# A change to a kernel

A Trainium2 kernel in raw Bass. Each change is traced through the code before it is run; then its result is given, and at the end why.

## The inputs

From the reference program:

~~~python
kernel_name = 'mk_adaln_d1_jaxref_r4_dd7f69'
_drawn_inputs = setup_inputs
def setup_inputs(seed: int=0):
    np.random.seed(seed)
    _w = jnp.asarray
    def _L0_attn_setup():
        import jax, jax.numpy as jnp
        import numpy as np
        BH = 32
        BW = 32
        key = jax.random.key(seed)
        k1, k2, k3, k4 = jax.random.split(key, 4)
        B, S, K, N = (2, 512, 1024, 1024)
        data = jax.random.normal(k1, (B, S, K), dtype=jnp.float32)
        weight = jax.random.normal(k2, (N, K), dtype=jnp.float32) * 0.02
        bias = jax.random.normal(k3, (N,), dtype=jnp.float32) * 0.02
        Nb, Kb = (N // BH, K // BW)
        block_on = jax.random.uniform(k4, (Nb, Kb)) < 0.3
        mask = jnp.repeat(jnp.repeat(block_on, BH, axis=0), BW, axis=1).astype(jnp.int32)
        return {'data': data, 'mask': mask, 'weight': weight, 'bias': bias}
    _L0_attn_in = _L0_attn_setup()
    def _L0_ffn_setup():
        import jax, jax.numpy as jnp
        import numpy as np
        D_MODEL = 1024
        D_FF = 2752
        def _dequant_matmul(x, w_int, s):
            w = w_int.astype(jnp.float32) * s
            return x @ w.T
        key = jax.random.key(seed)
        ks = jax.random.split(key, 7)
        x = jax.random.normal(ks[0], (4, 512, D_MODEL), dtype=jnp.float32)
        gate_w = jax.random.randint(ks[1], (D_FF, D_MODEL), -128, 128, dtype=jnp.int32)
        up_w = jax.random.randint(ks[2], (D_FF, D_MODEL), -128, 128, dtype=jnp.int32)
        down_w = jax.random.randint(ks[3], (D_MODEL, D_FF), -128, 128, dtype=jnp.int32)
        gate_s = jax.random.uniform(ks[4], (D_FF, 1), dtype=jnp.float32) * 0.01
        up_s = jax.random.uniform(ks[5], (D_FF, 1), dtype=jnp.float32) * 0.01
        down_s = jax.random.uniform(ks[6], (D_MODEL, 1), dtype=jnp.float32) * 0.01
        return {'x': x, 'gate_w': gate_w, 'gate_s': gate_s, 'up_w': up_w, 'up_s': up_s, 'down_w': down_w, 'down_s': down_s}
    _L0_ffn_in = _L0_ffn_setup()
    _L0_c = _w((lambda *s: np.random.randn(*s).astype(np.float32) * 0.05)(1, 1024))
    _L0_wmod = _w((lambda *s: np.random.randn(*s).astype(np.float32) * 0.05)(1024, 6 * 1024) * 1024 ** (-0.5))
    _d = {'L0_attn_data': _L0_attn_in['data'], 'L0_attn_mask': _L0_attn_in['mask'], 'L0_attn_weight': _L0_attn_in['weight'], 'L0_attn_bias': _L0_attn_in['bias'], 'L0_ffn_gate_w': _L0_ffn_in['gate_w'], 'L0_ffn_gate_s': _L0_ffn_in['gate_s'], 'L0_ffn_up_w': _L0_ffn_in['up_w'], 'L0_ffn_up_s': _L0_ffn_in['up_s'], 'L0_ffn_down_w': _L0_ffn_in['down_w'], 'L0_ffn_down_s': _L0_ffn_in['down_s'], 'L0_c': _L0_c, 'L0_wmod': _L0_wmod}
    _x0 = _d['L0_attn_data']
    _d['L0_attn_data'] = jax.random.normal(jax.random.fold_in(jax.random.key(seed), 1), (1, 2048, 1024), dtype=_x0.dtype)
    del _x0
    return _d
def setup_inputs(seed=0):
    import zlib
    import numpy as np
    out = dict(_drawn_inputs(seed))
    spreads = {}
    factors = {'L0_attn_bias': 7.937}
    for name, (base, spread) in spreads.items():
        noise = np.random.default_rng([zlib.crc32(name.encode()), seed]).standard_normal(out[name].shape)
        drawn = base * np.exp(spread * noise) if base else spread * noise
        out[name] = jnp.asarray(drawn.astype(out[name].dtype))
    for name, factor in factors.items():
        out[name] = (out[name] * factor).astype(out[name].dtype)
    return out
~~~

## The kernel

This version passes the check below. Parts that the changes do not touch are left out, as marked.

~~~python
from contextlib import ExitStack
import concourse.bass as bass
from concourse import mybir
F32 = mybir.dt.float32
F16 = mybir.dt.float16
I32 = mybir.dt.int32
ALU = mybir.AluOpType
ACT = mybir.ActivationFunctionType
AXX = mybir.AxisListType.X
P = 128
EPS = 1e-5
GATE_FLOOR = 0.25
def adaln_kernel(nc, data, mask, weight, bias, gate_w, gate_s, up_w, up_s, down_w, down_s, c_in, wmod, out):
    T, D = data.shape[1], data.shape[2]
    F = gate_w.shape[0]
    Q = 32
    A = P // Q
    KT = D // P
    KA = D // A
    NT = T // P
    H = 512
    FT = F // P
    FL = F - FT * P
    FA = FT * Q
    NF = FT + 1
    assert FL == P // 2 and NF % 2 == 0 and D == 2 * H and KA == KT * Q
    BT = H // P
    NB = T // H
    NQ = 4
    QB = D // Q // NQ
# ... lines 31 to 36 left out
    x1_d = nc.dram_tensor("x1_scratch", (NT, P, D), F32).ap()
    h_d = nc.dram_tensor("h_scratch", (NT, P, 2 * D), F16).ap()
    h_blk = h_d.rearrange("(b t) p e -> b p t e", t=BT)
    w_v = weight.rearrange("(q b j) (a k) -> q a j b k", q=NQ, j=Q, a=A)
    m_v = mask.rearrange("(q b j) (a k) -> q a j b k", q=NQ, j=Q, a=A)
    gu_v = [w[0:FT * P, :].rearrange("(b q j) (a k) -> q a j b k", b=A, j=Q, a=A) for w in (gate_w, up_w)]
    gu_l = [w[FT * P:F, :].rearrange("(b j) (a k) -> a j b k", j=Q, a=A) for w in (gate_w, up_w)]
    dn_v = down_w[:, 0:FT * P].rearrange("(d b j) (a g k) -> d g a j b k", b=A, j=Q, a=A, g=FC)
    dn_l = down_w[:, FT * P:F].rearrange("(b j) (a k) -> a j b k", j=Q, k=Q)
    mod_v = wmod.rearrange("(p t) n -> p t n", p=P)
    with ExitStack() as ctx:
        ctx.enter_context(nc.allow_non_contiguous_dma(reason="the scales of the weights, once, 22 KB"))
        def sem(name):
            return ctx.enter_context(nc.semaphore(name))
# ... lines 51 to 57 stand in the diff
        def carve(phase, nbytes, dt=F32):
            o = top[phase]
            top[phase] = o + nbytes
            assert top[phase] <= WORK, (phase, top[phase], WORK)
            v = work[:, o // 4:(o + nbytes) // 4]
            return v if dt == F32 else v.bitcast(dt)
        wT = carve(0, 4 * KT * D).rearrange("p (c n) -> p c n", c=KT)
        hT1 = [carve(0, 4 * D).rearrange("p (c t) -> p c t", c=KT) for _ in range(2)]
        xt = [carve(0, 4 * D) for _ in range(2)]
        xg = [carve(0, 4 * D) for _ in range(2)]
        x1 = [carve(0, 4 * D) for _ in range(2)]
        z1 = carve(0, 4 * D)
        z2 = carve(0, 4 * D)
        hf = carve(0, 4 * D)
        hs = [carve(0, 4 * D, F16).rearrange("p (s e) -> p s e", s=2) for _ in range(2)]
        ga = carve(0, 4 * D)
        gab = carve(0, 4 * D)
        NS = 3
        stg = [carve(0, 4 * D, I32) for _ in range(NS)]
        trn = [carve(0, 4 * D, I32) for _ in range(NS)]
        h2 = carve(1, 2 * 2 * H * NF, F16).rearrange("p (s c t) -> p s c t", s=2, c=NF)
        wd = carve(1, 2 * NF * D, F16).rearrange("p (c d) -> p c d", c=NF)
        hT_in = carve(1, 2 * 2 * D * BT, F16).rearrange("p (t e) -> p t e", t=BT)
        hT = hT_in.rearrange("p t (s c k) -> p s c t k", s=2, c=KT)
        io = [carve(1, 4 * H) for _ in range(4)]
# ... lines 83 to 85 left out
        DC = A * CF * Q
        dstg = carve(1, 4 * D, I32)
        dtrn = carve(1, 4 * D, I32)
        pre = wgu[:, :].bitcast(F32)
        wst = [pre[:, 2048 * k:2048 * (k + 1)] for k in range(2)]
        mst = [pre[:, 4096 + 2048 * k:4096 + 2048 * (k + 1)].bitcast(I32) for k in range(2)]
        NM = 3
        PIECE = KT * H
        mp = [pre[:, 8192 + PIECE * k:8192 + PIECE * (k + 1)] for k in range(NM)]
# ... lines 95 to 100 stand in the diff
        ident = carve(0, 4 * P)
# ... lines 102 to 115 stand in the diff
        rstd = [cols(1) for _ in range(2)]
        mhalf = cols(1)
        eps = cols(1)
        one = cols(1)
        two = cols(1)
        bmx = cols(4)
        bma = cols(4)
        sc = cols(10)
        spare = cols(5)
        pA = ctx.enter_context(nc.psum_tensor("pA", [P, 4, H], F32))
        pB = ctx.enter_context(nc.psum_tensor("pB", [P, 4, H], F32))
# ... lines 127 to 133 stand in the diff
        c_loaded = sem("c_loaded")
        silu_c_done = sem("silu_c_done")
        scales_loaded = sem("scales_loaded")
        bias_loaded = sem("bias_loaded")
# ... lines 138 to 142 left out
        acc_used = sem("acc_used")
        cols2_copied = sem("cols2_copied")
        m_loaded = [sem(f"m_loaded{k}") for k in range(2)]
        w_loaded = [sem(f"w_loaded{k}") for k in range(2)]
# ... lines 147 to 154 stand in the diff
        gb_ready = sem("gb_ready")
        bounds_in = sem("bounds_in")
        bounds_out = sem("bounds_out")
        dve_step = sem("dve_step")
# ... lines 159 to 177 left out
        unit_turned = sem("unit_turned")
        unit_cast = sem("unit_cast")
# ... lines 180 to 197 left out
        UNIT_INC = 16 * A
        ND = FC * (D // P) + 1
# ... lines 200 to 202 left out
        block = ctx.enter_context(nc.Block())
        class Tile:
            def __init__(self, j, o):
                self.j, self.o = j, o
                self.n, self.half, self.par = 2 * j + o, j + o // 2, o % 2
            def __add__(self, d):
                return Tile(self.j, self.o + d)
# ... lines 210 to 213 left out
        def each_tile(eng, step, first=0):
            for i in range(first, FIRST_LOOPED):
                step(Tile(0, i))
            with eng.Fori(0, PAIRS) as j:
                step(Tile(j, FIRST_LOOPED))
                step(Tile(j, FIRST_LOOPED + 1))
            for i in range(FIRST_LOOPED + 2 * PAIRS, NT + 1):
                step(Tile(0, i))
        def units(t):
            if static(t, 2, LAST):
                for s in range(NS):
                    r = NS * (t.o - 2) + s
                    yield s, 2 * NS * t.j + r, NS * t.j + r // 2, r % 2
            if not static(t, 0, LAST - 1) and static(t, 0, LAST):
                yield 0, NS * (NT - 2), FT, 0
        NU = 2 * FT + 1
# ... lines 230 to 235 stand in the diff
            by_tile = acc[v].rearrange("p (c a i) -> p a c i", c=KT, a=A)
            return [(by_tile[:, 2 * h + k], src[:, k * KA:(k + 1) * KA].rearrange("p (c i) -> p c i", c=KT))
                    for k in range(A // 2)]
        def wait_summed(eng, m):
            if m in DVE_SUMMED:
                eng.wait_ge(dve_summed, DVE_SUMMED[m])
            else:
                eng.wait_ge(pool_summed, POOL_SUMMED[m])
        @block.sync
        def _(sp):
            def load_x(t):
                sp.dma_start(xt[t.par], x_v[t.n]).then_inc(x_loaded[t.par], 16)
            def load_piece(m):
                if m >= NM:
                    wait_summed(sp, m - NM)
                dst = mp[m % NM].rearrange("p (t n) -> p t n", t=KT)
                sp.dma_start(dst, mod_v[:, :, m * H:(m + 1) * H]).then_inc(piece_loaded[m % NM], 16)
            def load_units(t):
                for s, u, c, g in units(t):
                    if static(t, 3, NT):
                        sp.wait_ge(unit_turned, u - NS + 1)
                    dst = stg[s].rearrange("p (b k) -> p b k", b=A)
                    for a in range(A):
                        rows = slice(Q * a, Q * (a + 1))
                        if isinstance(c, int) and c == FT:
                            for gg in range(2):
# ... lines 262 to 279 stand in the diff
            load_x(Tile(0, 0))
            load_piece(0)
            load_piece(1)
# ... lines 283 to 290 stand in the diff
                sp.wait_ge(x_copied, i + 1)
                sp.wait_ge(z_done[0], i + 1)
                load_x(Tile(0, i + 2))
            for m in range(6, 10):
                load_piece(m)
            def step(t):
                if static(t, 1, LAST - 3):
                    sp.wait_ge(z_done[0], t.n + 2)
                    sp.wait_ge(xg_ready, t.n + 2)
# ... lines 300 to 305 left out
            each_tile(sp, step, 1)
            sp.wait_ge(t_done[0], NT)
            sp.dma_start(ds, down_s.rearrange("n o -> o n").to_broadcast([P, D])).then_inc(ds_loaded, 16)
            def load_h(b):
                sp.dma_start(hT_in, h_blk[b].rearrange("p t e -> p t e")).then_inc(ht_loaded, 16)
            sp.wait_ge(unit_turned, NU)
            sp.wait_ge(xg_ready, NT)
            for k in range(2):
                sp.wait_ge(h_stored[k], 16 * (BT // 2))
            load_h(0)
            sp.wait_ge(unit_cast, NU)
            def load_dn(v, dq, fq):
                sp.wait_ge(dn_turned, v + PRIMED)
                for a in range(A):
                    dst = dstg[Q * a:Q * (a + 1), 0:DC].rearrange("p (b k) -> p b k", b=A)
                    sp.dma_start(dst, dn_v[dq, fq, a]).then_inc(dn_loaded, 16)
            with sp.Fori(0, D // P) as dq:
                for fq in range(FC):
                    load_dn(FC * dq + fq, dq, fq)
            sp.wait_ge(dn_turned, ND - 1 + PRIMED)
            for a in range(A):
                dst = dstg[Q * a:Q * (a + 1), :].rearrange("p (b k) -> p b k", k=Q)
                sp.dma_start(dst, dn_l[a % 2]).then_inc(dn_loaded, 16)
            sp.wait_ge(dn_cast, ND + PRIMED)
            G = 2 * BT
            def load_x1(b, g):
                if not isinstance(b, int) or b or g >= 4:
                    sp.wait_ge(res_stored[g % 4], 32 * b + 16 * (g // 4))
                sp.dma_start(io[g % 4], x1_d[BT * b + g // 2, :, (g % 2) * H:(g % 2 + 1) * H])\
                  .then_inc(x1_loaded[g % 4], 16)
            def store_block(b, last):
                for k in range(2):
                    sp.wait_ge(x1_stored[k], 16 * NT // 2)
                for g in range(4):
                    load_x1(b, g)
                if not last:
                    sp.wait_ge(gu_done, NF * b + NF)
                    for k in range(2):
                        sp.wait_ge(h_stored[k], 16 * NT // 2)
                    load_h(b + 1)
                for g in range(G):
                    sp.wait_ge(res_ready, G * b + g + 1 + PRIMED)
                    sp.dma_start(out_v[BT * b + g // 2, :, (g % 2) * H:(g % 2 + 1) * H], io[g % 4])\
# ... lines 349 to 352 left out
            with sp.Fori(1, NB - 1) as b:
                store_block(b, False)
            store_block(NB - 1, True)
            for k in range(4):
                sp.wait_ge(res_stored[k], 16 * (2 * NT // 4))
        @block.gpsimd
        def _(pool):
            pool.memset(small[:, :], 0.0).then_inc(consts_set, 1)
            pool.memset(ident, 0.0).then_inc(consts_set, 1)
            pool.memset(blk1, 0.0).then_inc(consts_set, 1)
# ... lines 363 to 365 left out
            for a in range(A):
                r = slice(Q * a, Q * (a + 1))
                pool.wait_ge(consts_set, 4 + a)
                pool.memset(blk1[r, r], 1.0).then_inc(consts_set, 1)
# ... lines 370 to 376 left out
            def link(*ins):
                for i in ins:
                    i.then_inc(pool_step, 1)
                steps[0] += len(ins)
                pool.wait_ge(pool_step, steps[0])
            def rstd_of(L, n):
                pool.wait_ge(mv_done[L], n + 1)
                pool.tensor_tensor(ve[L], mv[L][:, 1:2], eps, ALU.add).then_inc(ve_done[L], 1)
                pool.wait_ge(ve_done[L], n + 1)
                pool.tensor_tensor(rstd[L], ve[L], mhalf, ALU.pow).then_inc(rstd_done[L], 1)
            def add_bias(t):
                pool.wait_ge(x_loaded[t.par], 16 * t.half + 16)
                pool.tensor_tensor(xg[t.par], xt[t.par], gab, ALU.add).then_inc(xg_ready, 1)
# ... lines 390 to 393 left out
            def sum_right(v):
                pool.wait_ge(piece_scaled, {0: 1, 3: 2, 4: 3, 5: 4}[v])
                if v in (3, 4):
                    pool.wait_ge(acc_used, v - 1)
                w = mp[(2 * v + 1) % NM].rearrange("p (t n) -> p t n", t=KT)
                n = KT // 2
                while n > 1:
                    link(pool.tensor_tensor(w[:, 0:n], w[:, 0:n], w[:, n:2 * n], ALU.add))
                    n //= 2
# ... lines 403 to 414 stand in the diff
                pool.wait_ge(lo_ready, r.n + 1)
                pool.dma_start(h_d[r.n], hs[r.par].rearrange("p s e -> p (s e)")).then_inc(h_stored[r.par], 16)
            def step(t):
                tile = t.n if isinstance(t.n, int) else None
                if tile == 3:
                    pool.wait_ge(bounds_in, 4)
                    pool.partition_all_reduce(bma, bmx, P, bass.bass_isa.ReduceOp.max).then_inc(bounds_out, 1)
                if static(t, 0, LAST - 2):
                    rstd_of(0, t.n + 2)
                if tile in (1, 2, 4):
                    sum_right({1: 3, 2: 4, 4: 5}[tile])
                if tile == 0:
                    pool.wait_ge(ga_ready, 1)
                    pool.wait_ge(x_copied, 2)
                    for i in range(2):
                        pool.tensor_tensor(xg[i], xg[i], gab, ALU.add).then_inc(xg_ready, 1)
                for r in trailing(t):
                    lo_part(r)
                if static(t, 0, LAST):
                    rstd_of(1, t.n)
                    pool.wait_ge(x1_ready, t.n + 1)
                if static(t, 0, LAST - 2):
                    add_bias(t + 2)
                if static(t, 0, LAST):
                    pool.dma_start(x1_d[t.n], x1[t.par]).then_inc(x1_stored[t.par], 16)
            each_tile(pool, step)
            lo_part(Tile(0, LAST))
            def finish(q, k, loaded):
                pool.wait_ge(down_read, q + 1 + PRIMED)
                pool.tensor_tensor(tmp, tmp, gbs[:, (k % 2) * H:(k % 2 + 1) * H], ALU.mult).then_inc(scaled, 1)
                pool.wait_ge(scaled, q + 1)
                pool.wait_ge(x1_loaded[k], loaded)
                pool.tensor_tensor(io[k], tmp, io[k], ALU.add).then_inc(res_ready, 1)
# ... lines 448 to 452 left out
        def _(act):
# ... lines 454 to 456 left out
            def scale_right(v):
                m = 2 * v + 1
                act.wait_ge(piece_loaded[m % NM], PIECE_COUNT[m])
                w = mp[m % NM].rearrange("p (t n) -> p t n", t=KT)
                for t in range(KT):
                    last = act.activation(w[:, t], w[:, t], ACT.Copy, scale=csil[:, t:t + 1])
# ... lines 463 to 475 stand in the diff
            act.wait_ge(cols1_ready, 2)
            def shift_scale(dst, src, L):
                for c in range(KT):
                    last = act.activation(dst[:, c, :], src[:, c, :], ACT.Identity,
                                          scale=colm[:, (2 * L + 1) * KT + c:(2 * L + 1) * KT + c + 1],
                                          bias=colm[:, 2 * L * KT + c:2 * L * KT + c + 1])
# ... lines 482 to 484 left out
            hf_c = hf.rearrange("p (c t) -> p c t", c=KT)
            def turn_out(t):
                act.wait_ge(t_done[0], t.n + 1)
                if static(t, 2, NT):
# ... lines 489 to 494 stand in the diff
                    act.wait_ge(lo_ready, r.n)
                shift_scale(hf_c, z2T_c, 1).then_inc(hf_ready, 1)
                act.wait_ge(hf_ready, r.n + 1)
                if static(r, 2, NT):
                    act.wait_ge(h_stored[r.par], 16 * r.half)
                act.activation(hs[r.par][:, 0, :], hf, ACT.Copy).then_inc(hi_ready, 1)
            def step(t):
                tile = t.n if isinstance(t.n, int) else None
                if static(t, 0, LAST - 1):
                    turn_out(t + 1)
# ... lines 505 to 524 stand in the diff
            each_tile(act, step)
            def tile_out(n, c, k):
                act.wait_ge(gu_done, n + 1)
                act.wait_ge(h2_done, n + PRIMED)
                act.activation(silu, pA[:, 2 * k, :], ACT.Silu, scale=sgs[:, bass.ds(c, 1)]).then_inc(silu_done, 1)
                act.wait_ge(h2_done, n + 1 + PRIMED)
                act.activation(h2[:, 0, c, :], pA[:, 2 * k + 1, :], ACT.Copy, scale=1.0 / LO).then_inc(h2hi_done, 1)
            def last_tile_out(n):
                k, lo_h, up_h = 2 * ((NF - 1) % 2), slice(0, FL), slice(FL, P)
                act.wait_ge(gu_done, n + 1)
                act.wait_ge(h2_done, n + PRIMED)
                act.activation(silu[up_h], pA[lo_h, k, :], ACT.Silu, scale=sgs[lo_h, FT:NF]).then_inc(silu_done, 1)
                act.wait_ge(h2_done, n + 1 + PRIMED)
                act.activation(h2[lo_h, 0, FT, :], pA[up_h, k, :], ACT.Copy, scale=1.0 / LO)
                act.activation(h2[up_h, 0, FT, :], pA[up_h, k, :], ACT.Copy, scale=1.0 / LO).then_inc(h2hi_done, 1)
            def dn_out(v, dq, fq):
                act.wait_ge(dn_turned, v + 1 + PRIMED)
                dst = wd[:, CF * fq:CF * (fq + 1), bass.ds(P * dq, P)]
                act.activation(dst, dtrn[:, 0:DC].rearrange("p (c d) -> p c d", c=CF), ACT.Copy).then_inc(dn_cast, 1)
            def last_dn_out():
                act.wait_ge(dn_turned, ND + PRIMED)
                act.activation(wd[0:FL, FT, :], dtrn[0:FL, :], ACT.Copy)
                act.activation(wd[FL:P, FT, :], dtrn[FL:P, :], ACT.Copy, scale=1.0 / LO).then_inc(dn_cast, 1)
            def out_half(q, k):
                act.wait_ge(down_done, q + 1)
                act.wait_ge(res_ready, q + PRIMED)
                act.activation(tmp, pB[:, 2 * k, :], ACT.Copy).then_inc(tmp_ready, 1)
# ... lines 552 to 556 left out
            second_input(Tile(0, LAST))
# ... lines 558 to 562 left out
            with act.Fori(0, D // P) as j:
# ... lines 564 to 567 left out
            for c in range(2 * (D // P) + 2, FT - 1):
# ... lines 569 to 573 left out
            with act.Fori(1, NB) as b:
                with act.Fori(0, FT // 2) as j:
                    for k in range(2):
                        tile_out(NF * b + 2 * j + k, 2 * j + k, k)
                tile_out(NF * b + FT - 1, FT - 1, 0)
                last_tile_out(NF * b + FT)
                down_out(b)
        @block.tensor
        def _(pe):
# ... lines 583 to 591 left out
            def attend(t, h):
                if h == 0:
                    pe.wait_ge(hT1_ready, t.n + 1)
                    if static(t, 2, NT):
                        pe.wait_ge(pair_free, t.n - 1)
                for c in range(KT):
                    last = pe.matmul(pA[:, 2 * t.par + h, :], hT1[t.par][:, c, :], wT[:, c, h * H:(h + 1) * H],
                                     start=(c == 0), stop=(c == KT - 1))
                if h == 1:
                    last.then_inc(attn_done, 1)
            def columns(v, dst):
                for h in range(2):
                    wait_summed(pe, 2 * v + h)
                for c in range(KT):
                    last = pe.matmul(dst[:, c:c + 1], acc[v][:, P * c:P * (c + 1)], one, start=True, stop=True)
                last.then_inc(acc_used, 1)
            def gate_row(v, dst):
                for h in range(2):
                    wait_summed(pe, 2 * v + h)
                for h in range(2):
                    last = pe.matmul(dst[:, h * H:(h + 1) * H], two.to_broadcast([P, P]), acc[v][:, h * H:(h + 1) * H],
                                     start=True, stop=True)
# ... lines 614 to 633 stand in the diff
            attend(Tile(0, 1), 1)
            def step(t):
                tile = t.n if isinstance(t.n, int) else None
                if static(t, 0, LAST):
                    attend(t, 0)
# ... lines 639 to 642 left out
                if tile == 4:
                    transpose(1, Tile(0, 1))
                elif tile != 3:
# ... lines 646 to 648 left out
                if static(t, 0, LAST):
                    attend(t, 1)
                if tile == 3:
                    pe.wait_ge(pair_free, 3)
                    for v in (3, 4):
                        columns(v, colp2[:, KT * (v - 3):KT * (v - 2)])
                if tile == 4:
                    transpose(1, Tile(0, 2))
            each_tile(pe, step, 2)
            def gate_up(b, n, c, k):
                pe.wait_ge(ht_loaded, 16 * b + 16)
                pe.wait_ge(pair_free, NT + n - 1)
                for g in range(2):
                    for kc in range(KT):
                        for s in range(2):
                            last = pe.matmul(pA[:, 2 * k + g, :], wgu_u[:, 2 * c + g, P * kc:P * (kc + 1)], hT[:, s, kc],
                                             start=(kc == 0 and s == 0), stop=(kc == KT - 1 and s == 1))
                last.then_inc(gu_done, 1)
            def last_gate_up(n):
                pe.wait_ge(pair_free, NT + n - 1)
                for kc in range(KT):
                    for s in range(2):
                        last = pe.matmul(pA[:, 2 * ((NF - 1) % 2), :], wgu_u[:, 2 * FT, P * kc:P * (kc + 1)], hT[:, s, kc],
                                         start=(kc == 0 and s == 0), stop=(kc == KT - 1 and s == 1))
                last.then_inc(gu_done, 1)
            def down(b, ts, k):
                q = 2 * BT * b + 2 * ts + k
                pe.wait_ge(pair_free, NT + NF * b + FT)
                for c in range(FT):
                    for s in range(2):
                        pe.matmul(pB[:, 2 * k + s, :], h2[:, s, c, bass.ds(P * ts, P)], wd[:, c, k * H:(k + 1) * H],
                                  start=(c == 0), stop=(c == FT - 1 and s == 1))
                pe.wait_ge(pair_free, NT + NF * b + NF)
                pe.matmul(pB[:, 2 * k, :], h2[:, 0, FT, bass.ds(P * ts, P)], wd[:, FT, k * H:(k + 1) * H],
                          start=False, stop=True).then_inc(down_done, 1)
                pe.wait_ge(down_read, q + PRIMED)
            def ffn_block(b, first):
                pe.wait_ge(unit_cast, NU)
                if first:
                    gate_up(b, 0, 0, 0)
                    transpose(1, Tile(0, LAST))
# ... lines 690 to 705 left out
        def _(dve):
            steps = [0]
            def link(*ins):
                for i in ins:
                    i.then_inc(dve_step, 1)
                steps[0] += len(ins)
                dve.wait_ge(dve_step, steps[0])
            def stats(L, n, src):
                for h in range(2):
                    dve.bn_stats(bnst[L][:, 6 * h:6 * h + 6], src[:, h * H:(h + 1) * H])
                dve.drain()
                dve.bn_aggr(mv[L], bnst[L]).then_inc(mv_done[L], 1)
            def normalise(L, t):
                z, src = ((z1, xt[t.par]), (z2, x1[t.par]))[L]
# ... lines 720 to 722 left out
                dve.tensor_scalar(z.rearrange("p (c a i) -> p a c i", c=KT, a=A),
                                  src.rearrange("p (a c i) -> p a c i", c=KT, a=A),
                                  mv[L][:, 0:1], rstd[L], ALU.subtract, ALU.mult).then_inc(z_done[L], 1)
# ... lines 726 to 729 left out
            def residual(t):
# ... lines 731 to 733 left out
                ps = pA[:, 2 * t.par:2 * t.par + 2, :].rearrange("p h n -> p (h n)")
                dve.tensor_tensor(x1[t.par], ps, ga, ALU.mult).then_inc(pair_free, 1)
                dve.wait_ge(pair_free, t.n + 1)
                dve.wait_ge(xg_ready, t.n + 1)
                dve.tensor_tensor(x1[t.par], x1[t.par], xg[t.par], ALU.add).then_inc(x1_ready, 1)
                dve.wait_ge(x1_ready, t.n + 1)
                stats(1, t.n, x1[t.par])
            def turn_units(t):
                for s, u, c, g in units(t):
                    dve.wait_ge(unit_loaded[s], UNIT_INC * (t.n - 1) if not (isinstance(c, int) and c == FT)
                                else UNIT_INC * (NT - 2) + 2 * UNIT_INC)
                    if static(t, 3, NT):
                        dve.wait_ge(unit_cast, u - NS + 1)
                    dve.transpose(trn[s].rearrange("p (c b i) -> p c b i", c=KT, b=A),
                                  stg[s].rearrange("p (b c i) -> p c b i", b=A, c=KT)).then_inc(unit_turned, 1)
            def clamp_gate(dst, tmp_row, src):
                link(dve.tensor_scalar(tmp_row, src, 0.0, -0.5, ALU.is_ge, ALU.add))
                link(dve.tensor_scalar(dst.bitcast(I32), src.bitcast(I32), 0x7FFFFFFF, None, ALU.bitwise_and))
                link(dve.scalar_tensor_tensor(out=dst, in0=dst, scalar=2 * GATE_FLOOR, in1=tmp_row,
                                              op0=ALU.max, op1=ALU.mult))
            def sum_half(v, h):
                m = 2 * v + h
                dve.wait_ge(piece_loaded[m % NM], PIECE_COUNT[m])
                if v in (2, 3, 4):
                    dve.wait_ge(acc_used, v - 1)
                w = mp[m % NM].rearrange("p (t n) -> p t n", t=KT)
                link(*[dve.tensor_scalar(dst, src, csil[:, 0:1], None, ALU.mult) for dst, src in halves_of(v, h, w[:, 0])])
                for t in range(1, KT):
                    sums = [dve.scalar_tensor_tensor(out=dst, in0=src, scalar=csil[:, t:t + 1], in1=dst,
                                                     op0=ALU.mult, op1=ALU.add) for dst, src in halves_of(v, h, w[:, t])]
                    if t < KT - 1:
                        link(*sums)
                for i in sums:
# ... lines 767 to 773 stand in the diff
            dve.wait_ge(silu_c_done, 1)
            sum_half(0, 0)
# ... lines 776 to 790 stand in the diff
                dve.wait_ge(acc_used, 3)
                clamp_gate(ga, x1[1], rowp[0])
                dve.wait_ge(bias_loaded, 16)
                dve.tensor_tensor(gab, gab, ga, ALU.mult).then_inc(ga_ready, 1)
                dve.wait_ge(ga_ready, 1)
            def scales():
                dve.wait_ge(acc_used, 5)
                dve.wait_ge(scales_loaded, 16 * 2 * (A + 1))
                s_b, one_cb = colm[:, 2 * KT:3 * KT], colm[:, 3 * KT:4 * KT]
                link(dve.tensor_copy(s_b, colp2[:, 0:KT]))
# ... lines 801 to 809 stand in the diff
                def power(bound, p, s, inv):
                    link(dve.tensor_scalar(bound, bound, 2.0 ** -60, 2.0 ** 60, ALU.max, ALU.min))
                    link(dve.tensor_scalar(p.bitcast(I32), bound.bitcast(I32), 0x7F800000, None, ALU.bitwise_and))
                    link(dve.tensor_scalar(s.bitcast(I32), p.bitcast(I32), -1.0, float((2 * 127 + 14) << 23),
                                           ALU.mult, ALU.add))
                    link(dve.tensor_scalar(inv, p, 2.0 ** -14, None, ALU.mult))
                link(dve.tensor_scalar(b1, bma[:, 0:1], bma[:, 1:2], float(D) ** 0.5, ALU.add, ALU.mult))
                link(dve.tensor_scalar(g1, b1, float(D) ** 0.5 * W_MAX, None, ALU.mult))
                power(b1, p1, s1, i1)
                link(dve.tensor_scalar(u2, g1, bma[:, 3:4], None, ALU.mult))
                link(dve.tensor_scalar(b2, g1, bma[:, 2:3], u2, ALU.mult, ALU.mult))
                power(b2, p2, s2, i2)
                link(dve.tensor_scalar(s2, s2, LO, None, ALU.mult))
                link(dve.tensor_scalar(sgs, sgs, i1, None, ALU.mult))
                link(dve.tensor_scalar(sus, sus, i1, s2, ALU.mult, ALU.mult))
                dve.tensor_scalar(one_cb, one_cb, s1, None, ALU.mult).then_inc(cols2_ready, 1)
                dve.tensor_scalar(s_b, s_b, s1, None, ALU.mult).then_inc(cols2_ready, 1)
            def gate_b():
# ... lines 828 to 830 left out
                dve.scalar_tensor_tensor(out=gbs[:, :], in0=gbs[:, :], scalar=sc[:, 9:10], in1=ds,
                                         op0=ALU.mult, op1=ALU.mult).then_inc(gb_ready, 1)
            def step(t):
# ... lines 834 to 836 left out
                    scales()
                if not late_units:
                    turn_units(t)
                if static(t, 0, LAST - 2):
# ... lines 841 to 854 stand in the diff
                dve.wait_ge(silu_done, n + 1)
                up = pA[:, 2 * k + 1, :]
                dve.scalar_tensor_tensor(out=up, in0=up, scalar=sus[:, bass.ds(c, 1)], in1=silu, op0=ALU.mult, op1=ALU.mult)\
                   .then_inc(h2_done, 1)
                dve.wait_ge(h2_done, n + 1 + PRIMED)
                dve.wait_ge(h2hi_done, n + 1)
                dve.scalar_tensor_tensor(out=h2[:, 1, c, :], in0=h2[:, 0, c, :], scalar=-LO, in1=up,
                                         op0=ALU.mult, op1=ALU.add).then_inc(pair_free, 1)
            def last_tile_out(n):
                up_h = slice(FL, P)
                dve.wait_ge(silu_done, n + 1)
                up = pA[up_h, 2 * ((NF - 1) % 2), :]
                dve.scalar_tensor_tensor(out=up, in0=up, scalar=sus[up_h, FT:NF], in1=silu[up_h], op0=ALU.mult,
                                         op1=ALU.mult).then_inc(h2_done, 1)
                dve.wait_ge(h2_done, n + 1 + PRIMED)
                dve.wait_ge(h2hi_done, n + 1)
                dve.scalar_tensor_tensor(out=h2[up_h, 0, FT, :], in0=h2[up_h, 0, FT, :], scalar=-LO, in1=up,
                                         op0=ALU.mult, op1=ALU.add).then_inc(pair_free, 1)
            def turn_dn(v):
                dve.wait_ge(dn_loaded, A * 16 * (v + 1))
                dve.wait_ge(dn_cast, v + PRIMED)
                dve.transpose(dtrn[:, 0:DC].rearrange("p (c b i) -> p c b i", c=CF, b=A),
                              dstg[:, 0:DC].rearrange("p (b c i) -> p c b i", b=A, c=CF)).then_inc(dn_turned, 1)
            def down_out(b):
                with dve.Fori(0, BT) as ts:
                    for k in range(2):
                        dve.wait_ge(tmp_ready, 2 * BT * b + 2 * ts + k + 1)
                        dve.scalar_tensor_tensor(out=tmp, in0=pB[:, 2 * k + 1, :], scalar=1.0 / LO, in1=tmp,
                                                 op0=ALU.mult, op1=ALU.add).then_inc(down_read, 1)
            tile_out(0, 0, 0)
            tile_out(1, 1, 1)
            with dve.Fori(0, D // P) as j:
# ... lines 887 to 890 left out
            for c in range(2 * (D // P) + 2, FT - 1):
                tile_out(c, c, c % 2)
            tile_out(FT - 1, FT - 1, 0)
            dve.wait_ge(dn_loaded, A * 16 * ND)
# ... lines 895 to 898 left out
            with dve.Fori(1, NB) as b:
                with dve.Fori(0, FT // 2) as j:
                    for k in range(2):
                        tile_out(NF * b + 2 * j + k, 2 * j + k, k)
                tile_out(NF * b + FT - 1, FT - 1, 0)
                last_tile_out(NF * b + FT)
# ... lines 905 to 907 left out
def kernel(**inputs):
# ... lines 909 to 917 left out
    shape = np.asarray(inputs['L0_attn_data']).shape
# ... lines 919 to 922 left out
~~~

## The check

Each version is built for the chip and then run in the instruction-level simulator with its race detector on. The run must end, and the outputs must be finite and agree with the reference within bounds. A version can fail by a data race, a semaphore race, a deadlock, NaN or inf, wrong values, a read of memory that it has not written, or a refusal by the build. The simulator fills memory that was never written with NaN and refuses most reads of bytes that still belong to an earlier tile.

## Change 1, to the kernel above

~~~diff
--- before.py
+++ after.py
@@ -51,7 +51,7 @@
         wgu = ctx.enter_context(nc.sbuf_tensor("wgu", [P, FT * 2 * D + D], F16))
         wgu_u = wgu[:, :].rearrange("p (u e) -> p u e", e=D)
         gbs = ctx.enter_context(nc.sbuf_tensor("gbs", [P, D], F32))
-        small = ctx.enter_context(nc.sbuf_tensor("small", [P, 304], F32))
+        small = ctx.enter_context(nc.sbuf_tensor("small", [P, 208], F32))
         WORK = nc.sbuf_bytes_remaining // 64 * 64
         work = ctx.enter_context(nc.sbuf_tensor("work", [P, WORK // 4], F32))
         top = [0, 0]
@@ -95,6 +95,8 @@
         o = 8192 + NM * PIECE
         acc_a = pre[:, o:o + D]
         blk1 = pre[:, o + D:o + D + P]
+        o += D + P
+        msum = [pre[:, o + QB * KT * q:o + QB * KT * (q + 1)] for q in range(NQ)]
         acc = [acc_a, hf, acc_a, hf, acc_a, gbs[:, :]]
         ds = z1
         sgn = xt[0]
@@ -102,14 +104,14 @@
         used = [0]
         def cols(n):
             used[0] += n
-            assert used[0] <= 304
+            assert used[0] <= 208
             return small[:, used[0] - n:used[0]]
         cvec = cols(KT)
         csil = cols(KT)
         colm = cols(4 * KT)
         sgs = cols(NF)
         sus = cols(NF)
-        msum = [cols(QB * KT) for _ in range(2)]
+        mag = cols(NF)
         bnst = [cols(12) for _ in range(2)]
         mv = [cols(2) for _ in range(2)]
         ve = [cols(1) for _ in range(2)]
@@ -127,7 +129,7 @@
         z1T, z2T = pB[:, 0:2, :], pB[:, 2:4, :]
         colp = pB[:, 2, 0:2 * KT]
         colp2 = pA[:, 1, 0:2 * KT]
-        sump = pB[:, 3, 0:QB * KT]
+        sump = [pB[:, 3, QB * KT * q:QB * KT * (q + 1)] for q in range(NQ)]
         rowp = [pB[:, 2:4, :].rearrange("p h n -> p (h n)"),
                 pB[:, 0:2, :].rearrange("p h n -> p (h n)")]
         consts_set = sem("consts_set")
@@ -147,8 +149,8 @@
         mask_summed = sem("mask_summed")
         mask_total = sem("mask_total")
         mask_bits = sem("mask_bits")
-        w_masked = sem("w_masked")
-        w_turned = sem("w_turned")
+        w_masked = [sem(f"w_masked{k}") for k in range(2)]
+        w_turned = [sem(f"w_turned{k}") for k in range(2)]
         cols1_ready = sem("cols1_ready")
         cols2_ready = sem("cols2_ready")
         ga_ready = sem("ga_ready")
@@ -230,6 +232,10 @@
         assert NS * (NT - 2) == 2 * FT
         def trailing(t):
             return {0: [], 1: [], 2: [], 3: [Tile(0, 0)], 4: [Tile(0, 1), Tile(0, 2)]}.get(t.n if isinstance(t.n, int) else None, [t + (-2)])
+        def mask_quarter(eng, q):
+            w = wst[q % 2].rearrange("p (b i) -> p b i", i=Q)
+            bits = msum[q].rearrange("p (b o) -> p b o", o=1).to_broadcast([P, QB * KT, Q])
+            eng.tensor_tensor(w, w, bits, ALU.mult).then_inc(w_masked[q % 2], 1)
         def halves_of(v, h, src):
             if v in (2, 5):
                 return [(acc[v][:, h * H:(h + 1) * H], src)]
@@ -262,18 +268,17 @@
                                 sp.dma_start(dst[rows, 2 * gg:2 * gg + 2], gu_l[gg][a]).then_inc(unit_loaded[s], 16)
                         else:
                             sp.dma_start(dst[rows], gu_v[g][c, a]).then_inc(unit_loaded[s], 16)
-            def load_quarter(q):
+            def load_mask(q):
                 if q >= 2:
                     sp.wait_ge(mask_summed, q - 1)
                 for a in range(A):
-                    rows = slice(Q * a, Q * (a + 1))
-                    sp.dma_start(mst[q % 2].rearrange("p (b k) -> p b k", b=QB)[rows], m_v[q, a])\
+                    sp.dma_start(mst[q % 2].rearrange("p (b k) -> p b k", b=QB)[Q * a:Q * (a + 1)], m_v[q, a])\
                       .then_inc(m_loaded[q % 2], 16)
+            def load_weight(q):
                 if q >= 2:
-                    sp.wait_ge(w_turned, q - 1)
+                    sp.wait_ge(w_turned[q % 2], 1)
                 for a in range(A):
-                    rows = slice(Q * a, Q * (a + 1))
-                    sp.dma_start(wst[q % 2].rearrange("p (b k) -> p b k", b=QB)[rows], w_v[q, a])\
+                    sp.dma_start(wst[q % 2].rearrange("p (b k) -> p b k", b=QB)[Q * a:Q * (a + 1)], w_v[q, a])\
                       .then_inc(w_loaded[q % 2], 16)
             sp.wait_ge(consts_set, 1)
             sp.dma_start(cvec, c_in.rearrange("o (p t) -> (o p) t", p=P)).then_inc(c_loaded, 16)
@@ -283,8 +288,11 @@
             load_x(Tile(0, 1))
             load_piece(2)
             load_piece(3)
-            for q in range(NQ):
-                load_quarter(q)
+            for pair in range(NQ // 2):
+                for q in (2 * pair, 2 * pair + 1):
+                    load_mask(q)
+                for q in (2 * pair, 2 * pair + 1):
+                    load_weight(q)
             load_piece(4)
             load_piece(5)
             for i in range(2):
@@ -403,12 +411,10 @@
                 for (dst, a), (_, b) in zip(halves_of(v, 1, w[:, 0]), halves_of(v, 1, w[:, 1])):
                     pool.tensor_tensor(dst, a, b, ALU.add).then_inc(pool_summed, 1)
             sum_right(0)
-            for q in range(NQ):
+            for q in range(0, NQ, 2):
                 pool.wait_ge(mask_bits, q + 1)
-                pool.wait_ge(w_loaded[q % 2], A * 16 * (q // 2 + 1))
-                w = wst[q % 2].rearrange("p (b i) -> p b i", i=Q)
-                bits = msum[q % 2].rearrange("p (b o) -> p b o", o=1).to_broadcast([P, QB * KT, Q])
-                pool.tensor_tensor(w, w, bits, ALU.mult).then_inc(w_masked, 1)
+                pool.wait_ge(w_loaded[0], A * 16 * (q // 2 + 1))
+                mask_quarter(pool, q)
             def lo_part(r):
                 pool.wait_ge(hi_ready, r.n + 1)
                 pool.tensor_tensor(hs[r.par][:, 1, :], hf, hs[r.par][:, 0, :], ALU.subtract).then_inc(lo_ready, 1)
@@ -463,13 +469,6 @@
                 last.then_inc(piece_scaled, 1)
             act.wait_ge(silu_c_done, 1)
             scale_right(0)
-            wait_summed(act, 0)
-            act.dma_start(gab, bias.rearrange("(o n) -> o n", o=1).to_broadcast([P, D])).then_inc(bias_loaded, 16)
-            for s_in, s_col, r in ((gate_s, sgs, 0), (up_s, sus, P // 2)):
-                for a in range(A):
-                    src = s_in[FA * a:FA * (a + 1), :].rearrange("(c i) o -> i (c o)", i=Q)
-                    act.dma_start(s_col[Q * a:Q * (a + 1), 0:FT], src).then_inc(scales_loaded, 16)
-                act.dma_start(s_col[r:r + FL, FT:NF], s_in[FT * P:F, :]).then_inc(scales_loaded, 16)
             act.wait_ge(acc_used, 2)
             act.activation(colm[:, 0:KT], colp[:, 0:KT], ACT.Copy).then_inc(cols1_ready, 1)
             act.activation(colm[:, KT:2 * KT], colp[:, KT:2 * KT], ACT.Copy, bias=1.0).then_inc(cols1_ready, 1)
@@ -489,6 +488,16 @@
                     act.wait_ge(attn_done, t.n - 1)
                 shift_scale(hT1[t.par], z1T_c, 0).then_inc(hT1_ready, 1)
             turn_out(Tile(0, 0))
+            act.dma_start(gab, bias.rearrange("(o n) -> o n", o=1).to_broadcast([P, D])).then_inc(bias_loaded, 16)
+            for s_in, s_col, r in ((gate_s, sgs, 0), (up_s, sus, P // 2)):
+                for a in range(A):
+                    src = s_in[FA * a:FA * (a + 1), :].rearrange("(c i) o -> i (c o)", i=Q)
+                    act.dma_start(s_col[Q * a:Q * (a + 1), 0:FT], src).then_inc(scales_loaded, 16)
+                act.dma_start(s_col[r:r + FL, FT:NF], s_in[FT * P:F, :]).then_inc(scales_loaded, 16)
+            def cast_units(t):
+                for s, u, c, g in units(t):
+                    act.wait_ge(unit_turned, u + 1)
+                    act.activation(wgu_u[:, 2 * c + g, :], trn[s], ACT.Copy).then_inc(unit_cast, 1)
             def second_input(r):
                 act.wait_ge(t_done[1], r.n + 1)
                 if static(r, 1, NT):
@@ -505,20 +514,21 @@
                 if tile in (1, 2):
                     scale_right(tile + 2)
                 if tile == 2:
-                    act.wait_ge(w_turned, NQ)
+                    for k in range(2):
+                        act.wait_ge(w_turned[k], NQ // 2)
                 if tile == 3:
                     act.wait_ge(cols2_ready, 2)
-                if tile in (3, 4):
+                    second_input(Tile(0, 0))
+                elif tile == 4:
+                    second_input(Tile(0, 1))
+                    cast_units(Tile(0, 3))
+                    second_input(Tile(0, 2))
+                    scale_right(5)
+                    cast_units(t)
+                else:
+                    cast_units(t)
                     for r in trailing(t):
                         second_input(r)
-                for s, u, c, g in units(t):
-                    act.wait_ge(unit_turned, u + 1)
-                    act.activation(wgu_u[:, 2 * c + g, :], trn[s], ACT.Copy).then_inc(unit_cast, 1)
-                if tile not in (3, 4):
-                    for r in trailing(t):
-                        second_input(r)
-                if tile == 3:
-                    scale_right(5)
                 if tile == FIRST_LOOPED - 1:
                     wait_summed(act, 10)
                     wait_summed(act, 11)
@@ -614,20 +624,22 @@
                 last.then_inc(acc_used, 1)
             def mask_total_of(q):
                 pe.wait_ge(mask_summed, q + 1)
-                pe.matmul(sump, blk1, msum[q % 2], start=True, stop=True).then_inc(mask_total, 1)
+                pe.matmul(sump[q], blk1, msum[q], start=True, stop=True).then_inc(mask_total, 1)
             pe.wait_ge(consts_set, NCONST)
             transpose(0, Tile(0, 0))
-            for v in range(2):
-                columns(v, colp[:, KT * v:KT * (v + 1)])
+            columns(0, colp[:, 0:KT])
             mask_total_of(0)
+            mask_total_of(1)
+            columns(1, colp[:, KT:2 * KT])
             transpose(0, Tile(0, 1))
-            mask_total_of(1)
+            for k in range(2):
+                pe.wait_ge(w_turned[k], 1)
+            attend(Tile(0, 0), 0)
             mask_total_of(2)
-            pe.wait_ge(w_turned, NQ // 2)
-            attend(Tile(0, 0), 0)
             mask_total_of(3)
             attend(Tile(0, 1), 0)
-            pe.wait_ge(w_turned, NQ)
+            for k in range(2):
+                pe.wait_ge(w_turned[k], 2)
             attend(Tile(0, 0), 1)
             gate_row(2, rowp[0])
             transpose(0, Tile(0, 2))
@@ -767,7 +779,7 @@
                     i.then_inc(dve_summed, 1)
             def mask_sums(q):
                 dve.wait_ge(m_loaded[q % 2], A * 16 * (q // 2 + 1))
-                dve.tensor_reduce(msum[q % 2], mst[q % 2].rearrange("p (b i) -> p b i", i=Q), AXX, ALU.add)\
+                dve.tensor_reduce(msum[q], mst[q % 2].rearrange("p (b i) -> p b i", i=Q), AXX, ALU.add)\
                    .then_inc(mask_summed, 1)
             dve.wait_ge(consts_set, NCONST)
             norm1(Tile(0, 0))
@@ -776,15 +788,24 @@
             norm1(Tile(0, 1))
             for h in range(2):
                 sum_half(1, h)
-            mask_sums(0)
-            for q in range(NQ):
+            def mask_of(q):
                 dve.wait_ge(mask_total, q + 1)
-                dve.tensor_scalar(msum[q % 2], sump, 0.0, None, ALU.is_gt).then_inc(mask_bits, 1)
-                if q + 1 < NQ:
-                    mask_sums(q + 1)
-                dve.wait_ge(w_masked, q + 1)
+                dve.tensor_scalar(msum[q], sump[q], 0.0, None, ALU.is_gt).then_inc(mask_bits, 1)
+            def turn_quarter(q):
+                dve.wait_ge(w_masked[q % 2], q // 2 + 1)
                 dve.transpose(wT[:, :, QB * Q * q:QB * Q * (q + 1)].rearrange("p c (b i) -> p c b i", i=Q),
-                              wst[q % 2].rearrange("p (b c i) -> p c b i", b=QB, c=KT)).then_inc(w_turned, 1)
+                              wst[q % 2].rearrange("p (b c i) -> p c b i", b=QB, c=KT)).then_inc(w_turned[q % 2], 1)
+            for pair in range(NQ // 2):
+                even, odd = 2 * pair, 2 * pair + 1
+                mask_sums(even)
+                mask_sums(odd)
+                mask_of(even)
+                mask_of(odd)
+                dve.wait_ge(mask_bits, odd + 1)
+                dve.wait_ge(w_loaded[1], A * 16 * (pair + 1))
+                mask_quarter(dve, odd)
+                turn_quarter(odd)
+                turn_quarter(even)
             for h in range(2):
                 sum_half(2, h)
             def gate_a():
@@ -801,9 +822,9 @@
                 dve.tensor_scalar(one_cb, colp2[:, KT:2 * KT], 1.0, None, ALU.add).then_inc(cols2_copied, 1)
                 dve.wait_ge(cols2_copied, 1)
                 for k, v in enumerate((one_cb, s_b, sgs, sus)):
-                    mag = msum[0][:, 0:v.shape[1]]
-                    link(dve.scalar_tensor_tensor(out=mag, in0=v, scalar=-1.0, in1=v, op0=ALU.mult, op1=ALU.max))
-                    dve.tensor_reduce(bmx[:, k:k + 1], mag, AXX, ALU.max).then_inc(bounds_in, 1)
+                    m = mag[:, 0:v.shape[1]]
+                    link(dve.scalar_tensor_tensor(out=m, in0=v, scalar=-1.0, in1=v, op0=ALU.mult, op1=ALU.max))
+                    dve.tensor_reduce(bmx[:, k:k + 1], m, AXX, ALU.max).then_inc(bounds_in, 1)
                     dve.wait_ge(bounds_in, k + 1)
                 dve.wait_ge(bounds_out, 1)
                 b1, g1, p1, s1, i1, b2, u2, p2, s2, i2 = (sc[:, k:k + 1] for k in range(10))
@@ -841,14 +862,16 @@
                     norm1(t + 2)
                 if tile == 0:
                     gate_a()
+                if tile == 2:
+                    sum_half(4, 0)
                 if static(t, 1, NT):
                     normalise(1, t + (-1))
                 if static(t, 0, LAST):
                     residual(t)
                 if late_units:
                     turn_units(t)
-                if tile in (0, 1, 3):
-                    sum_half({0: 3, 1: 4, 3: 5}[tile], 0)
+                if tile in (1, 3):
+                    sum_half({1: 3, 3: 5}[tile], 0)
             each_tile(dve, step)
             gate_b()
             def tile_out(n, c, k):
~~~

### Trace

1. Hunks in diff order.
 - `small` shrinks from 304 to 208 columns.
 - `msum` becomes four slices of `pre` (the `wgu` bytes) after `blk1`.
 - `mag = cols(NF)` is new.
 - `sump` becomes four 64-column slices of PSUM bank `pB[:, 3]`.
 - `w_masked` and `w_turned` become pairs of semaphores.
 - `mask_quarter` is shared by Pool (quarters 0, 2) and Vector (1, 3).
 - SP loads masks and weights in pairs.
 - Act moves the bias and scale DMAs after `turn_out(Tile(0, 0))` and drops `wait_summed(act, 0)`.
 - Act tiles 3 and 4 reorder casts, `second_input` and `scale_right(5)`.
 - PE interleaves `mask_total_of` with `columns` and `attend`.
 - DVE does masks in pairs, and `scales` uses `mag`.
 - `sum_half(3, 0)` moves to tile 1 and `sum_half(4, 0)` to tile 2.

2. Space. The visible columns of `small` are 8+8+32+22+22+22 = 114, then 24+4+2+2 = 146, then four constants = 150, then 8+10+5 = 173, below 208. `wgu` has 43·1024 halves = 22016 words. `o` is 8192+3·4096 = 20480, `blk1` ends at 21632, and four `msum` slices of 64 end at 21888. Both fit. The `msum` words lie in unit 42 of `wgu_u`, the last unit cast, and `blk1` is in the same unit.

3. First reads of the new names. `msum[q]` is wholly written by `tensor_reduce(msum[q], ...)` before `pe.matmul(sump[q], blk1, msum[q])`, which waits for `mask_summed` q+1. `mag` is written by the linked `scalar_tensor_tensor` before its reduction.

4. Could SP's pairs deadlock? `load_mask(2)` waits for `mask_summed` 1 and `load_mask(3)` for 2; DVE reaches both in pair 0. `load_weight(2)` waits for `w_turned[0]` ≥ 1 and `load_weight(3)` for `w_turned[1]` ≥ 1, both given at the end of pair 0. For pair 0 the four loads have no such waits. `columns(1, ...)` now follows `mask_total_of(1)`, but DVE completes `sum_half(1, h)` before `mask_sums(0)` and needs no later `acc_used` there. No cycle.

5. Counts. `mask_bits` runs 1, 2, 3, 4, all by DVE. Pool waits for 1 at q=0 and 3 at q=2. DVE waits for `odd + 1`, so 2 and 4. `w_masked[0]` comes only from Pool and `w_masked[1]` only from DVE, with thresholds 1 and 2. PE waits for 1 of each `w_turned` before `attend(..., 0)`, which reads `wT` columns 0..511 = quarters 0 and 1, then for 2 of each before the right half. The mask buffers match their quarters, and DVE's own product is waited for before its transpose.

6. PSUM bank `pB[:, 3]`. Previously `sump` was one region. `mask_sums(q + 1)` was issued after the read of `sump`, and PE's matmul q+1 waited for `mask_summed` q+2. That reduction finished behind the read on DVE's strict FIFO, so read and next write were apart.
 Now DVE issues `mask_sums(0)`, `mask_sums(1)`, `mask_of(0)`, `mask_of(1)`. What orders the read `tensor_scalar(msum[0], sump[0], ...)` against the write `matmul(sump[1], ...)`?
 - The read waits only for `mask_total` ≥ 1, the first matmul.
 - The write waits only for `mask_summed` ≥ 2, the increment on `mask_sums(1)`, which stands before the read.
 - Neither waits for the other. PE has nothing between `mask_total_of(0)` and `mask_total_of(1)`.
 
 The bytes are disjoint: `sump[0]` is columns 0..63 and `sump[1]` is 64..127. The bank and all four quadrants are the same. The Trainium skill's PSUM page states that a TensorE write and a VectorE read of one bank × quadrant at once raise PSUM_COLLISION, disjoint columns included.

7. Is the overlap real in time? `mask_sums(1)` reduces 2048 elements per partition at one element per cycle, about 2.1 µs. The first total matmul has only 64 columns and can finish meanwhile. When `mask_summed` becomes 2, PE starts writing `sump[1]` and DVE, already satisfied on `mask_total`, starts reading `sump[0]`. Both are released by the same event. Pair 1 repeats this: `mask_of(2)` waits for `mask_total` 3 while `mask_total_of(3)` waits for `mask_summed` 4. `mask_of(1)` is safe in pair 0, as matmul 2 needs a later `mask_summed` 3.
 Does `start=True` damage the totals? It clears bits only, and each total is one matmul, so the data stay.

8. Moved DMAs. `gab`, `sgs` and `sus` are read after `bias_loaded` and `scales_loaded`. The dropped `wait_summed(act, 0)` guarded the left half of accumulator 0, not those bytes. `turn_out(Tile(0, 0))` needs `acc_used` 2, which PE supplies.

9. Piece sums. `load_piece(9)` waits for piece 6, summed by DVE at the end of tile 1. DVE's `norm1` of tile 3 before it uses x 3, loaded before pieces 6 to 9. Tile 2's `sum_half(4, 0)` needs piece 8 and `acc_used` 3 from `gate_row(2, ...)`. The per-engine sum order is unchanged. Where SP loads pieces 10 and 11 is left out.

10. Act tile 4 casts units 3 to 5 only after `second_input(Tile(0, 1))`, which needs PE's `transpose(1, Tile(0, 1))`. DVE's `turn_units` of tile 4 waits for `unit_cast` 4. If PE first needed DVE's later norm in that tile, a cycle would exist. The definition of `late_units` and PE's lines 639 to 642 are left out, so this stays open and carries no verdict. `scale_right(5)` in tile 4 precedes the printed `wait_summed(act, 11)`, if that tile is the one before the loops.

11. Weighing. Capacity, counts and the early order close. The earliest fault is the unordered pair on bank `pB[:, 3]`: PE writing `sump[1]` against DVE reading `sump[0]`, released together. The remaining doubt is whether the detector reports disjoint columns of one bank. The cast order in tile 4 is later and only possible. The forecast is a PSUM bank conflict.

Verdict before the run: it fails with a data race (chance of passing: 36 in 100).

### Result

The version failed with a data race.

~~~text
PsumBankConflict: PSUM bank conflict (core 0): PE WRITE(pB) and the earlier DVE READ(pB) both use PSUM bank 7, partitions 0-31, and nothing orders them: the earlier instruction is DVE instruction #59 and engine PE is only synchronized with DVE instructions through #58.
Prior Instruction I-3707 : DVE TensorScalarPtr wait:S[mask_total]>=1 out=[dt.float32@wgu_set+21632:[[22016, 128], [1, 64]]] in=[dt.float32@pB_set+1536:[[2048, 128], [1, 64]], 0] op0=AluOpType.is_gt reverse0=False op1=AluOpType.bypass reverse1=False apply_transpose=False is_tensor_scalar_addr=False is_scalar_tensor_tensor=False is_tensor_tensor_scan=False negate_second_output=False  update:S[mask_bits]++1
Current Instruction I-1671 :  PE Matmult wait:S[mask_summed]>=2 out=[dt.float32@pB_set+1600:[[2048, 128], [1, 64]]] in=[dt.float32@wgu_set+21696:[[22016, 128], [1, 64]], dt.float32@wgu_set+21504:[[22016, 128], [1, 128]]] start_tensor_calc=True stop_tensor_calc=True tile_size=(128, 128) tile_position=(0, 0)  update:S[mask_total]++1
~~~

## Trying a fix

Step 6's pair: PE's `sump[1]` write (`mask_summed`>=2) against DVE #59 reading `sump[0]` (`mask_total`>=1), bank 7; pair 1 repeats it. Reads must wait for both matmuls. Separately, Act's `second_input(Tile(0, 2))` awaits `lo_ready` 2, behind Pool's `sum_right(5)`, which awaits the later `scale_right(5)`.

~~~diff
--- before.py
+++ after.py
@@ -523,6 +523,6 @@
                     second_input(Tile(0, 1))
                     cast_units(Tile(0, 3))
+                    scale_right(5)
                     second_input(Tile(0, 2))
-                    scale_right(5)
                     cast_units(t)
                 else:
@@ -790,5 +790,5 @@
                 sum_half(1, h)
             def mask_of(q):
-                dve.wait_ge(mask_total, q + 1)
+                dve.wait_ge(mask_total, 2 * (q // 2) + 2)
                 dve.tensor_scalar(msum[q], sump[q], 0.0, None, ALU.is_gt).then_inc(mask_bits, 1)
             def turn_quarter(q):
~~~

Reads now wait for totals 2 and 4. PE needs only `mask_summed` 2 and 4 for them, both given before the reads, and matmul 2 still follows `mask_of(1)` through `mask_summed` 3. The swapped lines let Pool sum piece 11 and run `lo_part(Tile(0, 1))` before Act needs `lo_ready` 2. The risk is a cycle through left-out lines of SP, which load pieces 10 and 11, or through the late units. Chance of passing: 77 in 100.

The patched version passed the check.

The pass confirms that both edits together run without a race or deadlock; the patched version was not run on a chip. The changed threshold cures the bank fault and gives up overlapping each pair's first read with its second matmul. The swap was not tested alone; moving Pool's `sum_right(5)` behind its `lo_part` calls would also break the printed cycle. The forecast's "PE needs only" is false: for pair 1, PE also passes the waits for `w_turned` and `hT1_ready`.

## Why change 1 failed

The deciding rule comes from the Trainium skill's PSUM page: two engines may not access one bank and quadrant at once, even at disjoint columns. Before the change, issue order protected the single `sump`: `mask_sums(q + 1)` stood behind the read of total q, and the next matmul waited for that reduction.

The second fault falls under another rule: a wait must not stand, in its engine's program order, before the increment that the awaited engine itself needs first.

A chip would be harmed by the bank conflict whenever the two accesses overlap: an error status, and read data that can be wrong. No version was run on a chip.

The trace in hindsight. The forecast was right. Step 6 decided it and holds; the message also settles the doubt of step 11 about disjoint columns. Step 10 rests on left-out lines and misses the printed cycle in tile 4 between Act and Pool, which the try found; that cycle was not run alone. The race stands earlier in the program, so the reported result is unaffected. The first failure does not settle the cast-order doubt of step 10; the patched version's pass shows no hang there in its run.

To carry over. When a change batches several produce-and-read rounds that share a PSUM bank and quadrant, check that each PE write and each Vector read there are ordered, by a wait or by waits together with each engine's issue order, since separate columns give no protection. When work moves later on one engine, follow every wait in front of it to the engine that awaits its result.
